# A change to a kernel

A Trainium2 kernel in raw Bass. Each change is traced through the code before it is run; then its result is given, and at the end why.

## The inputs

From the reference program:

~~~python
kernel_name = 'mk_adj_ffn_d1_adj_r2_494dba'
_drawn_inputs = setup_inputs
def setup_inputs(seed: int=0):
    np.random.seed(seed)
    _w = jnp.asarray
    def _rec_inputs():
        import jax
        import jax.numpy as jnp
        _gk = jax.random.key(seed)
        x = -0.0002928 + 1 * jax.random.normal(jax.random.fold_in(_gk, 1), (32, 256, 256), jnp.float32)
        _a = jax.random.bernoulli(jax.random.fold_in(_gk, 2), 0.0625, (32, 256, 256))
        adj = _a.astype(jnp.int32)
        return (x, adj)
    x, adj = _rec_inputs()
    def _L0_gnn_setup():
        import jax, jax.numpy as jnp
        import numpy as np
        NEG_SLOPE = 0.2
        key = jax.random.key(seed)
        k1, k2, k3, k4, k5 = jax.random.split(key, 5)
        B, N, H = (8, 512, 256)
        node_features = jax.random.normal(k1, (B, N, H), dtype=jnp.float32)
        adjacency_matrix = jax.random.randint(k2, (B, N, N), 0, 2, dtype=jnp.int32)
        scale = 1.0 / np.sqrt(2 * H)
        attn_w_src = jax.random.uniform(k3, (H,), jnp.float32, -scale, scale)
        attn_w_dst = jax.random.uniform(k4, (H,), jnp.float32, -scale, scale)
        attn_b = jax.random.uniform(k5, (1,), jnp.float32, -scale, scale)
        return {'node_features': node_features, 'adjacency_matrix': adjacency_matrix, 'attn_w_src': attn_w_src, 'attn_w_dst': attn_w_dst, 'attn_b': attn_b}
    _L0_gnn_all = _L0_gnn_setup()
    _L0_gnn_in = {k: v for k, v in _L0_gnn_all.items() if k in ('attn_w_src', 'attn_w_dst', 'attn_b')}
    del _L0_gnn_all
    def _L0_ffn_setup():
        import jax, jax.numpy as jnp
        import numpy as np
        H = 256
        FF = 4 * H
        E = 8
        K = 2
        B, S = (4, 2048)
        key = jax.random.key(seed)
        ks = jax.random.split(key, 4)
        s = 0.02
        return {'x': jax.random.normal(ks[0], (B, S, H), dtype=jnp.float32), 'Wg': jax.random.normal(ks[1], (H, E), dtype=jnp.float32) * s, 'bg': jnp.zeros((E,), dtype=jnp.float32), 'W1': jax.random.normal(ks[2], (E, H, FF), dtype=jnp.float32) * s, 'b1': jnp.zeros((E, FF), dtype=jnp.float32), 'W2': jax.random.normal(ks[3], (E, FF, H), dtype=jnp.float32) * s, 'b2': jnp.zeros((E, H), dtype=jnp.float32)}
    _L0_ffn_all = _L0_ffn_setup()
    _L0_ffn_in = {k: v for k, v in _L0_ffn_all.items() if k in ('Wg', 'bg', 'W1', 'b1', 'W2', 'b2')}
    del _L0_ffn_all
    return {'x': x, 'adj': adj, 'L0_gnn_attn_w_src': _L0_gnn_in['attn_w_src'], 'L0_gnn_attn_w_dst': _L0_gnn_in['attn_w_dst'], 'L0_gnn_attn_b': _L0_gnn_in['attn_b'], 'L0_ffn_Wg': _L0_ffn_in['Wg'], 'L0_ffn_bg': _L0_ffn_in['bg'], 'L0_ffn_W1': _L0_ffn_in['W1'], 'L0_ffn_b1': _L0_ffn_in['b1'], 'L0_ffn_W2': _L0_ffn_in['W2'], 'L0_ffn_b2': _L0_ffn_in['b2']}
def setup_inputs(seed=0):
    import zlib
    import numpy as np
    out = dict(_drawn_inputs(seed))
    spreads = {'L0_ffn_bg': (0.0, 0.1), 'L0_ffn_b1': (0.0, 0.35), 'L0_ffn_b2': (0.0, 0.1)}
    factors = {}
    for name, (base, spread) in spreads.items():
        noise = np.random.default_rng([zlib.crc32(name.encode()), seed]).standard_normal(out[name].shape)
        drawn = base * np.exp(spread * noise) if base else spread * noise
        out[name] = jnp.asarray(drawn.astype(out[name].dtype))
    for name, factor in factors.items():
        out[name] = (out[name] * factor).astype(out[name].dtype)
    return out
~~~

## The kernel

This version passes the check below. Parts that the changes do not touch are left out, as marked.

~~~python
from contextlib import ExitStack
import concourse.bass as bass
from concourse import mybir
F32 = mybir.dt.float32
F16 = mybir.dt.float16
BF16 = mybir.dt.bfloat16
I32 = mybir.dt.int32
ALU = mybir.AluOpType
ACT = mybir.ActivationFunctionType
AX = mybir.AxisListType
P = 128
GRAPHS = 32
N = 256
H = 256
E = 8
FF = 1024
RB = N // P
KT = H // P
FT = FF // P
TOKENS = GRAPHS * N
# ... lines 21 to 26 left out
WORDS = H + 4
EPS = 1e-5
SLOPE = 0.2
BIG = 1e30
WSCALE = 256.0
U = 8
BATCH = 4
COLS = BATCH * RB
HALF = KT * FF
STAGES = 45
class At:
    def __init__(self, unit, m, o):
        self.unit, self.m, self.o = unit, m, o
        self.i = unit * m + o
    def back(self, n):
        return At(self.unit, self.m, self.o - n)
    def slot(self, n):
        return self.o % n
    def turn(self, n):
        return (self.unit // n) * self.m + self.o // n
    def within(self, n):
        return not isinstance(self.i, int) or 0 <= self.i < n
    def past(self, n):
        return not isinstance(self.i, int) or self.i >= n
def capped(value, n):
    return min(value, n) if isinstance(value, int) else value
def build_gat_moe(nc, x, adj, w_src, w_dst, attn_b, w_gate, b_gate, w1, b1, w2, b2, out):
# ... lines 54 to 60 left out
    with ctx:
        def sb(name, shape, dt):
            return ctx.enter_context(nc.sbuf_tensor(name, shape, dt))[tuple(slice(0, n) for n in shape)]
        def sem(name):
            return ctx.enter_context(nc.semaphore(name))
        ctx.enter_context(nc.allow_non_contiguous_dma(reason="a few small vectors"))
        ctx.enter_context(nc.allow_low_precision(reason="places are whole numbers below 2^24"))
        W = sb("W", [P, E * 4 * HALF], F16)
# ... lines 69 to 88 left out
        rowbuf = row_region[:, :].rearrange("p (c w) -> p c w", w=WORDS)
# ... lines 90 to 109 left out
        before = sb("before", [P, P], BF16)
        minus_eye = sb("minus_eye", [P, RB, N], F32)
        rank = sb("rank", [P, COLS, E], F32)
# ... lines 113 to 133 left out
        ad = [sb(f"ad{i}", [P, RB, 2], F32) for i in range(2)]
        rmax = sb("rmax", [P, RB], F32)
        rz = sb("rz", [P, RB], F32)
        rm = sb("rm", [P, RB], F32)
        ebias = [sb(f"ebias{i}", [P, 2, RB], F32) for i in range(2)]
        rinv = sb("rinv", [P, RB], F32)
        lg = sb("lg", [P, COLS, E], F32)
        lg2 = sb("lg2", [P, COLS, E], F32)
        hit = sb("hit", [P, COLS, E], F32)
        first = sb("first", [P, COLS, E], F32)
        second = sb("second", [P, COLS, E], F32)
        top1 = sb("top1", [P, COLS], F32)
        top2 = sb("top2", [P, COLS], F32)
        rank1 = sb("rank1", [P, COLS], F32)
        rank2 = sb("rank2", [P, COLS], F32)
        sel = sb("sel", [P, COLS, E], BF16)
# ... lines 150 to 156 stand in the diff
        cnt_i = sb("cnt_i", [P, E], I32)
        tiles_i = sb("tiles_i", [P, E], I32)
        tiles_f = sb("tiles_f", [P, E], F32)
        tile_end = sb("tile_end", [P, E], F32)
        coef = sb("coef", [P, E + 1], F32)
        past = e1_both[:, 0:TILES * (E + 1)].rearrange("p (t e) -> p t e", e=E + 1)
# ... lines 163 to 165 left out
        region_end = sb("region_end", [P, E], I32)
        tile_expert = sb("tile_expert", [P, TILES], I32)
        tile_base = sb("tile_base", [P, TILES], I32)
        bank = [ctx.enter_context(nc.psum_tensor(f"bank{i}", [P, 512], F32)) for i in range(4)]
        o_ps = ctx.enter_context(nc.psum_tensor("o_ps", [P, RB, 512], F32))
        bank += [None, None] + [ctx.enter_context(nc.psum_tensor(f"bank{i}", [P, 512], F32)) for i in (6, 7)]
        nfT_ps = bank[0][:, :].rearrange("p (k n) -> p k n", k=KT)
        s_ps = bank[1][:, :].rearrange("p (r n) -> p r n", r=RB)
        probsT_ps = bank[2][:, :].rearrange("p (j n) -> p j n", j=RB)
# ... lines 175 to 181 stand in the diff
        xT_ps = bank[0][:, :].rearrange("p (k n) -> p k n", k=KT)
        h_ps = [bank[1], bank[2], bank[3], bank[6]]
        h_ps = [b[:, :].rearrange("p (f n) -> p f n", f=2) for b in h_ps]
        y_ps = [o_ps[:, i, :].rearrange("p (s h) -> p s h", s=SUB) for i in range(2)]
# ... lines 186 to 204 left out
        ad_ready = sem("ad_ready")
        ad_copied = sem("ad_copied")
        diag_ready = sem("diag_ready")
        mask_ready = sem("mask_ready")
        scores_ready = sem("scores_ready")
        rowmax_steps = sem("rowmax_steps")
        exp_ready = sem("exp_ready")
# ... lines 212 to 220 left out
        logits_copied = sem("logits_copied")
        choose_steps = sem("choose_steps")
        prefix_ready = sem("prefix_ready")
        gate_exp = sem("gate_exp")
        rows_free = sem("rows_free")
        place_steps = sem("place_steps")
# ... lines 227 to 248 left out
        CHOOSE = 13
        PLACE = 12
# ... lines 251 to 262 left out
        def steps(eng, step):
# ... lines 264 to 274 left out
        def _(sp):
# ... lines 276 to 312 left out
            sp.dma_start(b2_sb[:, :, :].rearrange("p e h -> p (e h)"),
                         b2.rearrange("(a e) h -> a (e h)", a=1).to_broadcast((P, E * H))).then_inc(vectors_in, 16)
            def tick(k):
# ... lines 316 to 320 left out
                if isinstance(k.i, int) and k.i == U - 1:
# ... lines 322 to 324 left out
                    sp.dma_start(out[TOKENS:TOKENS + TRASH, :], template[:, 0, 0:H]).then_inc(trash_zeroed, 16)
# ... lines 326 to 358 left out
        def _(pool):
            done = [0]
            def const(ins):
                done[0] += 1
                ins.then_inc(const_steps, 1)
                pool.wait_ge(const_steps, done[0])
# ... lines 365 to 413 left out
            def root2(g):
                if g.within(GRAPHS):
# ... lines 416 to 419 left out
                    nc.gpsimd.tensor_tensor(var2[:, :], mv2[g.slot(2)][:, :, 1], eps[:, :], ALU.add)\
# ... lines 421 to 427 left out
            def scatter(g):
                if g.within(GRAPHS):
                    pool.wait_ge(xn_ready, 2 * (g.i + 1))
                    pool.wait_ge(place_steps, PLACE * (g.turn(BATCH) + 1))
                    settle(pool, "pool")
                    for r in range(RB):
                        c = RB * g.slot(8) + r
                        for places in (slot_1, slot_2):
# ... lines 436 to 449 stand in the diff
                pool.wait_ge(s, 16 * GRAPHS // 4)
            pool.wait_ge(trash_zeroed, 16)
            def step(t):
                v = t.back(2)
                if v.within(TILES):
# ... lines 455 to 457 left out
                    for s in range(SUB):
                        nc.gpsimd.indirect_dma_start(
                            out, bass.IndirectOffsetOnAxis(ap=place_tok[v.slot(2)][:, s:s + 1], axis=0),
                            yout[v.slot(2)][:, s, :], None, compute_op=ALU.add).then_inc(added, 16)
                        pool.wait_ge(added, 16 * (SUB * v.i + s + 1))
                        settle(pool, "pool")
                if t.within(TILES):
                    pool.wait_ge(xr_in[t.slot(2)], 16 * (t.turn(2) + 1))
                    settle(pool, "pool")
                    nc.gpsimd.tensor_copy(place_tok[t.slot(2)][:, :], xr[t.slot(2)][:, :, H].bitcast(I32))\
                        .then_inc(tok_copied, 1)
            steps(pool, step)
        @block.scalar
        def _(sc):
            nc_act = nc.scalar.activation
            def exps(g):
                if g.within(GRAPHS):
                    sc.wait_ge(rowmax_steps, 5 * (g.i + 1))
                    if g.past(2):
                        sc.wait_ge(probs_turned, g.i - 1)
                    for r in range(RB):
                        nc_act(e1[g.slot(2)][:, r, :], s_ps[:, r, :], ACT.Exp,
                               bias=ebias[g.slot(2)][:, 0, r:r + 1]).then_inc(exp_ready, 1)
                        nc_act(e2[g.slot(2)][:, r, :], s_ps[:, r, :], ACT.Exp,
                               bias=ebias[g.slot(2)][:, 1, r:r + 1], scale=SLOPE).then_inc(exp_ready, 1)
# ... lines 483 to 497 left out
            def copy_probsT(g):
                if g.within(GRAPHS):
                    sc.wait_ge(probs_turned, g.i + 1)
                    if g.past(2):
                        sc.wait_ge(attn_ready, g.i - 1)
                    nc_act(probsT[g.slot(2)], probsT_ps, ACT.Copy).then_inc(probsT_ready, 1)
            def normalise2(g):
                if g.within(GRAPHS):
                    sc.wait_ge(shift2_ready, g.i + 1)
                    sc.wait_ge(rows_free, g.i + 1)
                    p = g.slot(2)
                    for r in range(RB):
                        nc_act(rowbuf[:, RB * g.slot(8) + r, 0:H], x2[g.slot(4)][:, r, :], ACT.Identity,
                               bias=shift2[p][:, r:r + 1], scale=rstd2[p][:, r:r + 1]).then_inc(xn_ready, 1)
            def copy_xnT(g):
                if g.within(GRAPHS):
                    sc.wait_ge(xnT_ready, g.i + 1)
                    if g.past(2):
                        sc.wait_ge(logits_ready, g.i - 1)
                    nc_act(xnT[g.slot(2)], xnT_ps, ACT.Copy).then_inc(xnT_copied, 1)
            def gate(b):
                sc.wait_ge(choose_steps, CHOOSE * (b + 1))
                nc_act(gate_e[:, :], gate_e[:, :], ACT.Exp).then_inc(gate_exp, 1)
            def split_hi(q):
                sc.wait_ge(w_in[q % 2], 16 * (q // 2 + 1))
                if q // 2 >= 4:
                    sc.wait_ge(plan_steps, PLAN)
                    for s in x2_stored:
                        sc.wait_ge(s, 16 * GRAPHS // 4)
# ... lines 527 to 541 stand in the diff
            ticks(sc, tick)
            for q in range(4):
                split_hi(q)
            def x_hi(t):
# ... lines 546 to 550 left out
            def silu(t):
                if t.within(TILES):
                    e = sc.value_load(tile_expert[0:1, bass.ds(t.i, 1)], min_val=0, max_val=E - 1)
                    for j in range(4):
# ... lines 555 to 558 left out
                        for f in range(2):
                            ins = nc_act(act[j % 2][:, f, :], h_ps[j][:, f, :], ACT.Silu,
                                         bias=b1T[:, bass.ds(e * FT + 2 * j + f, 1)], scale=1.0 / WSCALE)
                        ins.then_inc(silu_ready, 1)
# ... lines 563 to 573 left out
            nc_act(gate_e[:, 0:1], ones[:, 0:1], ACT.Silu).then_inc(passed["act"], 1)
            x_hi(At(2, 0, 0))
            def step(t):
                weigh(t.back(2))
                silu(t)
                x_hi(t.back(-1))
# ... lines 580 to 582 left out
            steps(sc, step)
        @block.vector
        def _(dve):
# ... lines 586 to 590 left out
            v.tensor_copy(ad_bias[:, :, 0], attn_b_sb[:, 0:1].to_broadcast((P, RB))).then_inc(vconst_done, 1)
# ... lines 592 to 595 left out
            def stats1(g):
                if g.within(GRAPHS):
                    dve.wait_ge(x_in[g.slot(8)], 16 * (g.turn(8) + 1))
                    if g.past(1):
# ... lines 600 to 605 stand in the diff
                    settle(dve, "dve")
                    for r in range(RB):
                        v.bn_aggr(mv1[g.slot(2)][:, r, :], stat1[:, r, :]).then_inc(stats1_steps, 1)
            def stats2(g):
                if g.within(GRAPHS):
                    dve.wait_ge(x2_steps, 3 * (g.i + 1))
                    if g.past(1):
# ... lines 613 to 618 stand in the diff
                    settle(dve, "dve")
                    for r in range(RB):
                        v.bn_aggr(mv2[g.slot(2)][:, r, :], stat2[:, r, :]).then_inc(stats2_steps, 1)
            def shifts1(g):
                if g.within(GRAPHS):
                    dve.wait_ge(root1_steps, 2 * (g.i + 1))
                    if g.past(2):
                        dve.wait_ge(nf_ready, 2 * (g.i - 1))
                    p = g.slot(2)
                    v.scalar_tensor_tensor(out=shift1[p][:, :], in0=mv1[p][:, :, 0], scalar=-1.0, in1=rstd1[p][:, :],
                                           op0=ALU.mult, op1=ALU.mult).then_inc(shift1_ready, 1)
            def shifts2(g):
                if g.within(GRAPHS):
                    dve.wait_ge(root2_steps, 2 * (g.i + 1))
                    if g.past(2):
                        dve.wait_ge(xn_ready, 2 * (g.i - 1))
                    p = g.slot(2)
                    v.scalar_tensor_tensor(out=shift2[p][:, :], in0=mv2[p][:, :, 0], scalar=-1.0, in1=rstd2[p][:, :],
                                           op0=ALU.mult, op1=ALU.mult).then_inc(shift2_ready, 1)
            def mask(g):
                if g.within(GRAPHS):
                    dve.wait_ge(adj_in[g.slot(4)], 16 * (g.turn(4) + 1))
                    if g.past(2):
                        dve.wait_ge(scores_ready, g.i - 1)
                    v.tensor_tensor(noedge[g.slot(2)], adjb[g.slot(4)], minus_eye[:, :, :], ALU.is_equal)\
                        .then_inc(mask_ready, 1)
            def copy_ad(g):
                if g.within(GRAPHS):
                    dve.wait_ge(ad_ready, g.i + 1)
                    v.tensor_tensor(ad[g.slot(2)][:, :, :], ad_ps, ad_bias[:, :, :], ALU.add).then_inc(ad_copied, 1)
            def spread(g):
                if g.within(GRAPHS):
                    dve.wait_ge(ad_copied, g.i + 1)
                    if g.past(2):
                        dve.wait_ge(scores_ready, g.i - 1)
                    v.tensor_tensor(diag[g.slot(2)], ident[:, :].unsqueeze(1).to_broadcast((P, RB, P)),
# ... lines 655 to 679 stand in the diff
                    p = g.slot(2)
                    v.tensor_tensor(e1[p], e1[p], e2[p], ALU.max).then_inc(probs_ready, 1)
            def residual(g):
                if g.within(GRAPHS):
                    dve.wait_ge(attn_ready, g.i + 1)
# ... lines 685 to 694 stand in the diff
                                               in1=xb[g.slot(8)][:, r, :], op0=ALU.mult, op1=ALU.add)\
                            .then_inc(x2_steps, 1)
            def copy_logits(g):
                if g.within(GRAPHS):
                    dve.wait_ge(logits_ready, g.i + 1)
                    c = RB * g.slot(BATCH)
                    v.tensor_tensor(lg[:, c:c + RB, :], lg_ps, bg_sb[:, :, :], ALU.add).then_inc(logits_copied, 1)
# ... lines 702 to 772 stand in the diff
                n[0] += 1
                ins.then_inc(plan_steps, 1)
                dve.wait_ge(plan_steps, n[0])
            def over_tiles(a, width):
                return a.unsqueeze(1).to_broadcast((P, TILES, width))
            link(v.tensor_copy(region_end[:, :], free_at[:, :]))
            link(v.tensor_tensor(tiles_f[:, :], free_at[:, :], coef[:, 0:E], ALU.subtract))
            link(v.tensor_scalar(cnt_i[:, :], tiles_f[:, :], float(TILE - 1), None, ALU.add))
            link(v.tensor_scalar(tiles_i[:, :], cnt_i[:, :], TILE.bit_length() - 1, None, ALU.logical_shift_right))
            link(v.tensor_scalar(tiles_f[:, :], tiles_i[:, :], 1.0, None, ALU.max))
            link(v.tensor_tensor_scan(tile_end[:, :], ones[:, 0:E], tiles_f[:, :], 0.0, ALU.mult, ALU.add))
            link(v.tensor_tensor(tiles_f[:, :], tile_end[:, :], tiles_f[:, :], ALU.subtract))
            link(v.scalar_tensor_tensor(out=coef[:, 0:E], in0=tiles_f[:, :], scalar=-float(TILE), in1=coef[:, 0:E],
                                        op0=ALU.mult, op1=ALU.add))
            link(v.memset(coef[:, E:E + 1], 1e6))
            link(v.tensor_tensor(past[:, :, 0:E], over_tiles(tile_end[:, :], E),
                                 tile_no[:, :].unsqueeze(2).to_broadcast((P, TILES, E)), ALU.is_le))
            link(v.tensor_reduce(tile_e[:, :], past[:, :, 0:E], AX.X, ALU.add))
            link(v.tensor_scalar(tile_rank[:, :], tile_e[:, :], -1.0, float(E), ALU.mult, ALU.add))
            link(v.tensor_scalar(tile_expert[:, :], tile_e[:, :], float(E - 1), None, ALU.min))
            link(v.tensor_tensor(past[:, :, :], over_tiles(expert_no[:, :], E + 1),
                                 tile_e[:, :].unsqueeze(2).to_broadcast((P, TILES, E + 1)), ALU.is_equal))
# ... lines 795 to 800 left out
            def split_lo(q):
                dve.wait_ge(w_hi, q + 1)
                a = w_at(q // 2, 2 * (q % 2))
                v.scalar_tensor_tensor(out=W[:, a + HALF:a + 2 * HALF], in0=stage[q % 2][:, :], scalar=WSCALE,
                                       in1=W[:, a:a + HALF], op0=ALU.mult, op1=ALU.subtract).then_inc(w_lo, 1)
# ... lines 806 to 824 left out
            def sum_up(t):
                if t.within(TILES):
# ... lines 827 to 830 left out
                    v.scalar_tensor_tensor(out=ysum[t.slot(2)][:, :, :], in0=y_ps[t.slot(2)], scalar=1.0 / WSCALE,
                                           in1=b2_sb[:, bass.ds(e, 1), :].to_broadcast((P, SUB, H)),
                                           op0=ALU.mult, op1=ALU.add).then_inc(ysum_ready, 1)
            def weights(t):
                if t.within(TILES):
                    r = xr[t.slot(2)]
                    dve.wait_ge(xr_in[t.slot(2)], 16 * (t.turn(2) + 1))
# ... lines 838 to 858 left out
        def _(pe):
# ... lines 860 to 863 left out
            def turn_nf(g):
                if g.within(GRAPHS):
# ... lines 866 to 868 left out
                    for r in range(RB):
                        for k in range(KT):
                            ins = tp(nfT_ps[:, k, r * P:(r + 1) * P], nf[g.slot(4)][:, r, k * P:(k + 1) * P],
                                     ident[:, :])
                    ins.then_inc(nfT_ready, 1)
            def attend(g):
                if g.within(GRAPHS):
# ... lines 876 to 878 left out
                    for r in range(RB):
                        for j in range(RB):
                            ins = mm(o_ps[:, r, 0:H + 1], probsT[g.slot(2)][:, j, r * P:(r + 1) * P],
                                     nf[g.slot(4)][:, j, 0:H + 1], start=(j == 0), stop=(j == RB - 1))
                    ins.then_inc(attn_ready, 1)
            def node_scores(g):
                if g.within(GRAPHS):
# ... lines 886 to 891 stand in the diff
                                     start=(k == 0), stop=(k == KT - 1))
                    ins.then_inc(ad_ready, 1)
            def edge_scores(g):
                if g.within(GRAPHS):
                    pe.wait_ge(diag_ready, g.i + 1)
                    pe.wait_ge(mask_ready, g.i + 1)
                    if g.past(1):
                        pe.wait_ge(exp_ready, 4 * g.i)
                    for j in range(RB):
                        mm(s_ps[:, :, j * P:(j + 1) * P], ones[:, :],
                           diag[g.slot(2)][:, j, :].unsqueeze(1).to_broadcast((P, RB, P)), start=(j == 0), stop=False)
                    mm(s_ps, minus_big[:, :], noedge[g.slot(2)], start=False, stop=True).then_inc(scores_ready, 1)
            def turn_probs(g):
                if g.within(GRAPHS):
                    pe.wait_ge(probs_ready, g.i + 1)
                    if g.past(1):
                        pe.wait_ge(probsT_ready, g.i)
                    for r in range(RB):
                        for j in range(RB):
                            ins = tp(probsT_ps[:, j, r * P:(r + 1) * P], e1[g.slot(2)][:, r, j * P:(j + 1) * P],
                                     ident[:, :])
                    ins.then_inc(probs_turned, 1)
            def turn_xn(g):
                if g.within(GRAPHS):
                    pe.wait_ge(xn_ready, 2 * (g.i + 1))
                    if g.past(1):
                        pe.wait_ge(xnT_copied, g.i)
                    for r in range(RB):
                        for k in range(KT):
                            ins = tp(xnT_ps[:, k, r * P:(r + 1) * P],
                                     rowbuf[:, RB * g.slot(8) + r, k * P:(k + 1) * P], ident[:, :])
                    ins.then_inc(xnT_ready, 1)
# ... lines 924 to 941 stand in the diff
                       sel[:, c:c + 1, :].to_broadcast((P, COLS - 1 - c, E)), start=False, stop=(c == COLS - 2))
                for c in range(COLS):
                    ins = mm(tot_ps, ones_bf[:, :], sel[:, c, :], start=(c == 0), stop=(c == COLS - 1))
                ins.then_inc(prefix_ready, 1)
# ... lines 946 to 958 stand in the diff
                if t.within(TILES):
                    pe.wait_ge(xr_in[t.slot(2)], 16 * (t.turn(2) + 1))
                    if t.past(1):
                        pe.wait_ge(xT_lo, t.i)
                    for s in range(SUB):
                        for k in range(KT):
                            ins = tp(xT_ps[:, k, s * P:(s + 1) * P], xr[t.slot(2)][:, s, k * P:(k + 1) * P],
                                     ident[:, :])
                    ins.then_inc(xT_ready, 1)
            def hidden(t):
                if t.within(TILES):
# ... lines 970 to 973 left out
                    for j in range(4):
# ... lines 975 to 977 left out
                        for f in (2 * j, 2 * j + 1):
                            n = 0
                            for k in range(KT):
                                for part, xT in ((0, xTh), (0, xTl), (1, xTh)):
                                    at = (part * HALF + k * FF + f * P)
                                    ins = mm(h_ps[j][:, f % 2, :], W[:, bass.ds(e * (4 * HALF) + at, P)],
                                             xT[t.slot(2)][:, k, :], start=(n == 0), stop=(n == 5))
                                    n += 1
                        ins.then_inc(hidden_ready, 1)
            def result(t):
                if t.within(TILES):
# ... lines 989 to 993 left out
                    for s in range(SUB):
                        n = 0
                        for f in range(FT):
                            for src, part in ((hi, 2), (lo, 2), (hi, 3)):
                                at = part * HALF + f * H
                                ins = mm(y_ps[t.slot(2)][:, s, :], src[:, f, s * P:(s + 1) * P],
                                         W[:, bass.ds(e * (4 * HALF) + at, H)], start=(n == 0), stop=(n == 3 * FT - 1))
                                n += 1
                    ins.then_inc(y_ready, 1)
# ... lines 1003 to 1026 left out
~~~

## The check

Each version is built for the chip and then run in the instruction-level simulator with its race detector on. The run must end, and the outputs must be finite and agree with the reference within bounds. A version can fail by a data race, a semaphore race, a deadlock, NaN or inf, wrong values, a read of memory that it has not written, or a refusal by the build. The simulator fills memory that was never written with NaN and refuses most reads of bytes that still belong to an earlier tile.

## Change 1, to the kernel above

~~~diff
--- before.py
+++ after.py
@@ -150,7 +150,7 @@
         gate_e = sb("gate_e", [P, COLS], F32)
         gate_w1 = sb("gate_w1", [P, COLS], F32)
         slot_f = sb("slot_f", [P, COLS, E], F32)
-        slot_s = sb("slot_s", [P, COLS, E], F32)
+        slot_s = [sb(f"slot_s{i}", [P, COLS, E], F32) for i in range(2)]
         slot_1 = sb("slot_1", [P, 2 * COLS], I32)
         slot_2 = sb("slot_2", [P, 2 * COLS], I32)
         free_at = sb("free_at", [P, E], F32)
@@ -175,7 +175,7 @@
         xnT_ps = bank[6][:, :].rearrange("p (k n) -> p k n", k=KT)
         small = bank[7]
         ad_ps = small[:, 0:RB * 2].rearrange("p (r a) -> p r a", r=RB)
-        lg_ps = bank[3][:, 0:RB * E].rearrange("p (r e) -> p r e", r=RB)
+        lg_ps = small[:, 16:16 + RB * E].rearrange("p (r e) -> p r e", r=RB)
         pre_ps = bank[3][:, 64:64 + COLS * E].rearrange("p (c e) -> p c e", c=COLS)
         tot_ps = bank[3][:, 128:128 + E]
         b1T_ps = small[:, 256:256 + E * FT]
@@ -436,14 +436,14 @@
                             nc.gpsimd.indirect_dma_start(rows, bass.IndirectOffsetOnAxis(ap=places[:, c:c + 1], axis=0),
                                                          rowbuf[:, c, :], None).then_inc(scatter_done[g.slot(8)], 16)
             def free(g):
-                if g.within(GRAPHS):
+                if g.within(GRAPHS - 8):
                     pool.wait_ge(scatter_done[g.slot(8)], 64 * (g.turn(8) + 1))
                     pool.sem_inc(rows_free, 1)
             def tick(k):
+                free(k.back(14))
+                root2(k.back(6))
                 scatter(k.back(13))
                 root1(k)
-                root2(k.back(5))
-                free(k.back(13))
             pool.sem_inc(rows_free, 8)
             ticks(pool, tick)
             for i, s in enumerate(x2_stored):
@@ -527,15 +527,15 @@
                 a = w_at(q // 2, 2 * (q % 2))
                 nc_act(W[:, a:a + HALF], stage[q % 2][:, :], ACT.Copy, scale=WSCALE).then_inc(w_hi, 1)
             def tick(k):
-                normalise2(k.back(6))
                 normalise(k.back(1))
                 exps(k.back(3))
+                b = k.back(12)
+                if k.o % BATCH == 0 and b.within(GRAPHS):
+                    gate(b.turn(BATCH))
                 copy_probsT(k.back(4))
                 copy_nfT(k.back(1))
-                copy_xnT(k.back(6))
-                b = k.back(11)
-                if k.o % BATCH == 3 and b.within(GRAPHS):
-                    gate(b.turn(BATCH))
+                copy_xnT(k.back(7))
+                normalise2(k.back(6))
             sc.wait_ge(const_steps, 3)
             nc_act(gate_e[:, 0:1], ones[:, 0:1], ACT.Exp).then_inc(passed["act"], 1)
             sc.wait_ge(passed["act"], 1)
@@ -600,6 +600,7 @@
                         dve.wait_ge(stats1_steps, 4 * g.i)
                     for r in range(RB):
                         v.bn_stats(stat1[:, r, :], xb[g.slot(8)][:, r, :]).then_inc(stats1_steps, 1)
+                    yield
                     dve.wait_ge(stats1_steps, 4 * g.i + 2)
                     if g.past(2):
                         dve.wait_ge(shift1_ready, g.i - 1)
@@ -613,6 +614,7 @@
                         dve.wait_ge(stats2_steps, 4 * g.i)
                     for r in range(RB):
                         v.bn_stats(stat2[:, r, :], x2[g.slot(4)][:, r, :]).then_inc(stats2_steps, 1)
+                    yield
                     dve.wait_ge(stats2_steps, 4 * g.i + 2)
                     if g.past(2):
                         dve.wait_ge(shift2_ready, g.i - 1)
@@ -655,25 +657,27 @@
                                     ad[g.slot(2)][:, :, 1:2].to_broadcast((P, RB, P)), ALU.mult)\
                         .then_inc(diag_ready, 1)
             def row_max(g):
-                if not g.within(GRAPHS):
-                    return
-                n = [0]
-                def link(ins):
-                    n[0] += 1
-                    ins.then_inc(rowmax_steps, 1)
-                    dve.wait_ge(rowmax_steps, 5 * g.i + n[0])
-                a = ad[g.slot(2)][:, :, 0]
-                dve.wait_ge(ad_copied, g.i + 1)
-                dve.wait_ge(scores_ready, g.i + 1)
-                link(v.tensor_reduce(rmax[:, :], s_ps, AX.X, ALU.max))
-                link(v.tensor_tensor(rz[:, :], rmax[:, :], a, ALU.add))
-                link(v.scalar_tensor_tensor(out=rm[:, :], in0=rz[:, :], scalar=SLOPE, in1=rz[:, :],
-                                            op0=ALU.mult, op1=ALU.max))
-                if g.past(2):
-                    dve.wait_ge(exp_ready, 4 * (g.i - 1))
-                link(v.tensor_tensor(ebias[g.slot(2)][:, 0, :], a, rm[:, :], ALU.subtract))
-                link(v.scalar_tensor_tensor(out=ebias[g.slot(2)][:, 1, :], in0=a, scalar=SLOPE, in1=rm[:, :],
-                                            op0=ALU.mult, op1=ALU.subtract))
+                if g.within(GRAPHS):
+                    a = ad[g.slot(2)][:, :, 0]
+                    done = 5 * g.i
+                    dve.wait_ge(ad_copied, g.i + 1)
+                    dve.wait_ge(scores_ready, g.i + 1)
+                    v.tensor_reduce(rmax[:, :], s_ps, AX.X, ALU.max).then_inc(rowmax_steps, 1)
+                    yield
+                    dve.wait_ge(rowmax_steps, done + 1)
+                    v.tensor_tensor(rz[:, :], rmax[:, :], a, ALU.add).then_inc(rowmax_steps, 1)
+                    yield
+                    dve.wait_ge(rowmax_steps, done + 2)
+                    v.scalar_tensor_tensor(out=rm[:, :], in0=rz[:, :], scalar=SLOPE, in1=rz[:, :],
+                                           op0=ALU.mult, op1=ALU.max).then_inc(rowmax_steps, 1)
+                    yield
+                    dve.wait_ge(rowmax_steps, done + 3)
+                    if g.past(2):
+                        dve.wait_ge(exp_ready, 4 * (g.i - 1))
+                    v.tensor_tensor(ebias[g.slot(2)][:, 0, :], a, rm[:, :], ALU.subtract)\
+                        .then_inc(rowmax_steps, 1)
+                    v.scalar_tensor_tensor(out=ebias[g.slot(2)][:, 1, :], in0=a, scalar=SLOPE, in1=rm[:, :],
+                                           op0=ALU.mult, op1=ALU.subtract).then_inc(rowmax_steps, 1)
             def join(g):
                 if g.within(GRAPHS):
                     dve.wait_ge(exp_ready, 4 * (g.i + 1))
@@ -685,10 +689,10 @@
                     if g.past(1):
                         dve.wait_ge(x2_steps, 3 * g.i)
                     v.reciprocal(rinv[:, :], o_ps[:, :, H]).then_inc(x2_steps, 1)
+                    yield
                     dve.wait_ge(x2_steps, 3 * g.i + 1)
                     if g.past(4):
                         dve.wait_ge(x2_stored[g.slot(4)], 16 * g.turn(4))
-                    if g.past(4):
                         dve.wait_ge(xn_ready, 2 * (g.i - 3))
                     for r in range(RB):
                         v.scalar_tensor_tensor(out=x2[g.slot(4)][:, r, :], in0=o_ps[:, r, 0:H], scalar=rinv[:, r:r + 1],
@@ -702,71 +706,118 @@
             def over_experts(a):
                 return a.unsqueeze(2).to_broadcast((P, COLS, E))
             def choose(b):
-                n = [0]
-                def link(ins):
-                    n[0] += 1
-                    ins.then_inc(choose_steps, 1)
-                    dve.wait_ge(choose_steps, CHOOSE * b + n[0])
+                flat = lambda t: t[:, :, :].rearrange("p c e -> p (c e)")
+                done = CHOOSE * b
                 dve.wait_ge(logits_copied, BATCH * (b + 1))
-                link(v.tensor_reduce(top1[:, :], lg[:, :, :], AX.X, ALU.max))
-                link(v.tensor_tensor(hit[:, :, :], lg[:, :, :], over_experts(top1[:, :]), ALU.is_equal))
-                link(v.tensor_tensor(hit[:, :, :], hit[:, :, :], rank[:, :, :], ALU.mult))
-                link(v.tensor_reduce(rank1[:, :], hit[:, :, :], AX.X, ALU.max))
-                link(v.tensor_tensor(first[:, :, :], rank[:, :, :], over_experts(rank1[:, :]), ALU.is_equal))
-                link(v.scalar_tensor_tensor(out=lg2[:, :, :].rearrange("p c e -> p (c e)"),
-                                            in0=first[:, :, :].rearrange("p c e -> p (c e)"), scalar=-BIG,
-                                            in1=lg[:, :, :].rearrange("p c e -> p (c e)"),
-                                            op0=ALU.mult, op1=ALU.add))
-                link(v.tensor_reduce(top2[:, :], lg2[:, :, :], AX.X, ALU.max))
-                link(v.tensor_tensor(hit[:, :, :], lg2[:, :, :], over_experts(top2[:, :]), ALU.is_equal))
-                link(v.tensor_tensor(hit[:, :, :], hit[:, :, :], rank[:, :, :], ALU.mult))
-                link(v.tensor_reduce(rank2[:, :], hit[:, :, :], AX.X, ALU.max))
-                link(v.tensor_tensor(second[:, :, :], rank[:, :, :], over_experts(rank2[:, :]), ALU.is_equal))
-                link(v.tensor_tensor(sel[:, :, :], first[:, :, :], second[:, :, :], ALU.add))
-                link(v.tensor_tensor(gate_e[:, :], top2[:, :], top1[:, :], ALU.subtract))
-                assert n[0] == CHOOSE, n
+                v.tensor_reduce(top1[:, :], lg[:, :, :], AX.X, ALU.max).then_inc(choose_steps, 1)
+                yield
+                dve.wait_ge(choose_steps, done + 1)
+                v.tensor_tensor(hit[:, :, :], lg[:, :, :], over_experts(top1[:, :]), ALU.is_equal)\
+                    .then_inc(choose_steps, 1)
+                yield
+                dve.wait_ge(choose_steps, done + 2)
+                v.tensor_tensor(hit[:, :, :], hit[:, :, :], rank[:, :, :], ALU.mult).then_inc(choose_steps, 1)
+                yield
+                dve.wait_ge(choose_steps, done + 3)
+                v.tensor_reduce(rank1[:, :], hit[:, :, :], AX.X, ALU.max).then_inc(choose_steps, 1)
+                yield
+                dve.wait_ge(choose_steps, done + 4)
+                v.tensor_tensor(first[:, :, :], rank[:, :, :], over_experts(rank1[:, :]), ALU.is_equal)\
+                    .then_inc(choose_steps, 1)
+                yield
+                dve.wait_ge(choose_steps, done + 5)
+                v.scalar_tensor_tensor(out=flat(lg2), in0=flat(first), scalar=-BIG, in1=flat(lg),
+                                       op0=ALU.mult, op1=ALU.add).then_inc(choose_steps, 1)
+                yield
+                dve.wait_ge(choose_steps, done + 6)
+                v.tensor_reduce(top2[:, :], lg2[:, :, :], AX.X, ALU.max).then_inc(choose_steps, 1)
+                yield
+                dve.wait_ge(choose_steps, done + 7)
+                v.tensor_tensor(hit[:, :, :], lg2[:, :, :], over_experts(top2[:, :]), ALU.is_equal)\
+                    .then_inc(choose_steps, 1)
+                yield
+                dve.wait_ge(choose_steps, done + 8)
+                v.tensor_tensor(hit[:, :, :], hit[:, :, :], rank[:, :, :], ALU.mult).then_inc(choose_steps, 1)
+                yield
+                dve.wait_ge(choose_steps, done + 9)
+                v.tensor_reduce(rank2[:, :], hit[:, :, :], AX.X, ALU.max).then_inc(choose_steps, 1)
+                yield
+                dve.wait_ge(choose_steps, done + 10)
+                v.tensor_tensor(second[:, :, :], rank[:, :, :], over_experts(rank2[:, :]), ALU.is_equal)\
+                    .then_inc(choose_steps, 1)
+                v.tensor_tensor(gate_e[:, :], top2[:, :], top1[:, :], ALU.subtract).then_inc(choose_steps, 1)
+                yield
+                dve.wait_ge(choose_steps, done + 12)
+                v.tensor_tensor(sel[:, :, :], first[:, :, :], second[:, :, :], ALU.add).then_inc(choose_steps, 1)
             def place(b, half):
-                n = [0]
-                def link(ins):
-                    n[0] += 1
-                    ins.then_inc(place_steps, 1)
-                    dve.wait_ge(place_steps, PLACE * b + n[0])
                 mine = slice(half * COLS, (half + 1) * COLS)
+                done = PLACE * b
+                def after(n):
+                    dve.wait_ge(place_steps, done + n)
+                dve.wait_ge(prefix_ready, b + 1)
+                dve.wait_ge(choose_steps, CHOOSE * (b + 1))
+                v.tensor_tensor(slot_f[:, :, :], pre_ps, free_at[:, :].unsqueeze(1).to_broadcast((P, COLS, E)),
+                                ALU.add).then_inc(place_steps, 1)
                 dve.wait_ge(gate_exp, b + 1)
-                dve.wait_ge(prefix_ready, b + 1)
-                link(v.tensor_tensor(slot_f[:, :, :], pre_ps, free_at[:, :].unsqueeze(1).to_broadcast((P, COLS, E)),
-                                     ALU.add))
-                link(v.tensor_tensor(free_at[:, :], tot_ps, free_at[:, :], ALU.add))
-                link(v.tensor_tensor(slot_s[:, :, :], slot_f[:, :, :], first[:, :, :], ALU.mult))
-                link(v.tensor_reduce(slot_1[:, mine], slot_s[:, :, :], AX.X, ALU.add))
-                link(v.tensor_tensor(slot_s[:, :, :], slot_f[:, :, :], second[:, :, :], ALU.mult))
-                link(v.tensor_reduce(slot_2[:, mine], slot_s[:, :, :], AX.X, ALU.add))
-                link(v.tensor_copy(rowbuf[:, mine, H + 3], rank1[:, :]))
-                link(v.tensor_scalar(gate_w1[:, :], gate_e[:, :], 1.0, None, ALU.add))
-                link(v.reciprocal(gate_w1[:, :], gate_w1[:, :]))
-                link(v.tensor_tensor(rowbuf[:, mine, H + 1], gate_e[:, :], gate_w1[:, :], ALU.mult))
-                link(v.tensor_tensor(rowbuf[:, mine, H + 2], gate_w1[:, :], rowbuf[:, mine, H + 1], ALU.subtract))
-                link(v.tensor_scalar(rowbuf[:, mine, H].bitcast(I32), rowbuf[:, mine, H].bitcast(I32),
-                                     2 * BATCH * N, None, ALU.add))
-                assert n[0] == PLACE, n
+                v.tensor_scalar(gate_w1[:, :], gate_e[:, :], 1.0, None, ALU.add).then_inc(place_steps, 1)
+                after(1)
+                v.tensor_tensor(slot_s[0][:, :, :], slot_f[:, :, :], first[:, :, :], ALU.mult)\
+                    .then_inc(place_steps, 1)
+                v.tensor_tensor(slot_s[1][:, :, :], slot_f[:, :, :], second[:, :, :], ALU.mult)\
+                    .then_inc(place_steps, 1)
+                after(2)
+                v.reciprocal(gate_w1[:, :], gate_w1[:, :]).then_inc(place_steps, 1)
+                after(4)
+                v.tensor_reduce(slot_1[:, mine], slot_s[0][:, :, :], AX.X, ALU.add).then_inc(place_steps, 1)
+                v.tensor_reduce(slot_2[:, mine], slot_s[1][:, :, :], AX.X, ALU.add).then_inc(place_steps, 1)
+                after(5)
+                v.tensor_tensor(rowbuf[:, mine, H + 1], gate_e[:, :], gate_w1[:, :], ALU.mult)\
+                    .then_inc(place_steps, 1)
+                v.tensor_tensor(free_at[:, :], tot_ps, free_at[:, :], ALU.add).then_inc(place_steps, 1)
+                v.tensor_copy(rowbuf[:, mine, H + 3], rank1[:, :]).then_inc(place_steps, 1)
+                v.tensor_scalar(rowbuf[:, mine, H].bitcast(I32), rowbuf[:, mine, H].bitcast(I32),
+                                2 * BATCH * N, None, ALU.add).then_inc(place_steps, 1)
+                after(8)
+                v.tensor_tensor(rowbuf[:, mine, H + 2], gate_w1[:, :], rowbuf[:, mine, H + 1], ALU.subtract)\
+                    .then_inc(place_steps, 1)
+                after(PLACE)
+            def go_on(steps):
+                next(steps, None)
             def tick(k):
+                b = k.back(11)
+                choice = choose(b.turn(BATCH)) if k.o % BATCH == 3 and b.within(GRAPHS) else iter(())
+                peak, first_norm = row_max(k.back(3)), stats1(k)
+                second_norm, sum_up_x2 = stats2(k.back(5)), residual(k.back(5))
+                shifts1(k.back(1))
+                go_on(peak)
+                go_on(first_norm)
+                go_on(peak)
+                copy_ad(k.back(2))
+                go_on(peak)
+                copy_logits(k.back(8))
+                go_on(first_norm)
+                go_on(peak)
+                go_on(choice)
+                go_on(sum_up_x2)
+                go_on(choice)
+                spread(k.back(2))
+                go_on(choice)
+                go_on(sum_up_x2)
+                go_on(choice)
                 shifts2(k.back(6))
-                shifts1(k.back(1))
-                row_max(k.back(3))
-                copy_ad(k.back(2))
-                spread(k.back(2))
+                go_on(choice)
+                mask(k.back(1))
+                go_on(choice)
+                go_on(second_norm)
+                go_on(choice)
+                join(k.back(3))
+                go_on(choice)
+                go_on(second_norm)
+                for _ in choice:
+                    pass
                 b = k.back(12)
                 if k.o % BATCH == 0 and b.within(GRAPHS):
                     place(b.turn(BATCH), (b.o // BATCH) % 2)
-                copy_logits(k.back(7))
-                residual(k.back(5))
-                stats2(k.back(5))
-                stats1(k)
-                mask(k.back(1))
-                join(k.back(3))
-                b = k.back(10)
-                if k.o % BATCH == 2 and b.within(GRAPHS):
-                    choose(b.turn(BATCH))
             ticks(dve, tick)
             n = [0]
             def link(ins):
@@ -886,6 +937,8 @@
                     pe.wait_ge(nfT_copied, g.i + 1)
                     if g.past(1):
                         pe.wait_ge(ad_copied, g.i)
+                    if g.past(7):
+                        pe.wait_ge(logits_copied, g.i - 6)
                     for r in range(RB):
                         for k in range(KT):
                             ins = mm(ad_ps[:, r, :], nfT[g.slot(2)][:, k, r * P:(r + 1) * P], w_sd[:, k, :],
@@ -924,18 +977,16 @@
             def gate_logits(g):
                 if g.within(GRAPHS):
                     pe.wait_ge(xnT_copied, g.i + 1)
+                    pe.wait_ge(ad_copied, capped(g.i + 6, GRAPHS))
                     if g.past(1):
                         pe.wait_ge(logits_copied, g.i)
-                    if g.o % BATCH == 1 and g.past(4):
-                        pe.wait_ge(place_steps, PLACE * g.turn(BATCH))
                     for r in range(RB):
                         for k in range(KT):
                             ins = mm(lg_ps[:, r, :], xnT[g.slot(2)][:, k, r * P:(r + 1) * P], wg_sb[:, k, :],
                                      start=(k == 0), stop=(k == KT - 1))
                     ins.then_inc(logits_ready, 1)
             def count(b):
-                pe.wait_ge(logits_copied, capped(BATCH * b + BATCH + 1, GRAPHS))
-                pe.wait_ge(choose_steps, CHOOSE * b + 12)
+                pe.wait_ge(choose_steps, CHOOSE * (b + 1))
                 mm(pre_ps, before[:, :], sel[:, :, :], start=True, stop=False)
                 for c in range(COLS - 1):
                     mm(pre_ps[:, c + 1:COLS, :], ones_bf[:, :],
@@ -946,13 +997,13 @@
             def tick(k):
                 attend(k.back(5))
                 node_scores(k.back(2))
-                gate_logits(k.back(7))
                 turn_probs(k.back(4))
                 turn_nf(k.back(1))
-                turn_xn(k.back(6))
+                gate_logits(k.back(8))
+                turn_xn(k.back(7))
                 edge_scores(k.back(2))
-                b = k.back(11)
-                if k.o % BATCH == 3 and b.within(GRAPHS):
+                b = k.back(12)
+                if k.o % BATCH == 0 and b.within(GRAPHS):
                     count(b.turn(BATCH))
             ticks(pe, tick)
             def turn_x(t):
~~~

### Trace

1. Hunks in order.
 - `slot_s` becomes two [P, 8, 8] F32 buffers (256 B more per partition).
 - `lg_ps` moves from bank 3 to `small` (bank 7), columns 16–31.
 - Pool: `free` covers g < 24; `free(k-14)`, `root2(k-6)`, `scatter(k-13)`, `root1(k)`.
 - Scalar: `gate` moves to k % 4 == 0 with b = k-12; `copy_xnT(k-7)`; `normalise2(k-6)` goes last.
 - Vector: `stats1`, `stats2`, `row_max`, `residual` and `choose` become generators; `place` is reordered; `tick` interleaves them, with `copy_logits(k-8)`.
 - PE: `node_scores` gains a `logits_copied` wait; `gate_logits` gains an `ad_copied` wait and loses a `place_steps` wait; `count` loses its `logits_copied` wait; `gate_logits(k-8)`, `turn_xn(k-7)`, `count` at b = k-12.

2. `slot_s`. Both halves are written in `place` (steps 3 and 4) before the reductions read them behind `after(4)`. No other printed use of the old name remains.

3. Bank 7 layout. `ad_ps` takes columns 0–3, `lg_ps` 16–31, `b1T_ps` 256–319. The bytes are disjoint, but it is one 2 KiB bank on all 128 partitions. The Trainium skill's PSUM page states that two engines on one bank × quadrant collide even at disjoint columns. So each PE write to `lg_ps` must be ordered against each Vector read of `ad_ps`, and the reverse. Each accumulation group here runs to its end before the next start on the in-order PE, so bit clearing does no harm; only the collision is in question.

4. Direction one: `node_scores` writes while `copy_logits` reads. `node_scores(g)` runs in PE tick g+2. The last earlier `gate_logits` ran in tick g+1, on graph g-7. Its copy is counted by `logits_copied` ≥ g-6, exactly what `pe.wait_ge(logits_copied, g.i - 6)` asks when `g.past(7)`. For g = 7: the wait is for 1, so graph 0's logits are out. For g = 31: 25, so graphs 0–24. Closed.

5. Direction two: `gate_logits` writes while `copy_ad` reads. `gate_logits(g)` runs in PE tick g+8, after `node_scores(k.back(2))` of that same tick, on graph g+6. To have graph g+6's copy finished, `ad_copied` must reach g+7. The line is `pe.wait_ge(ad_copied, capped(g.i + 6, GRAPHS))`. First trip, g = 0, tick 8: `node_scores(6)` has written `ad_ps`, and the wait asks for 6, meaning graphs 0–5. The copy of graph 6 is not included. Middle trip, g = 16: node graph 22, wait 22, graphs 0–21. At g = 25, node graph 31, the wait is 31, again one short. From g = 26 the wait is 32 and no later ad copy exists.

6. Does another wait order `copy_ad(6)` before `gate_logits(0)`? In PE tick 8 the instructions ahead are `attend(3)`, `node_scores(6)`, `turn_probs(4)`, `turn_nf(7)`.
 - `node_scores(6)` waits for `ad_copied` 6, graphs 0–5.
 - `turn_probs(4)` waits for `probs_ready` 5, from `join(4)` in Vector tick 7.
 - `turn_nf(7)` has its waits at lines left out; the producer, `normalise(7)`, opens Scalar tick 8 and can lean on `shifts1(7)`, which Vector tick 8 issues first, ahead of `copy_ad(6)`.
 - `gate_logits(0)` itself waits for `xnT_copied` 1, from Scalar tick 7.
 For later g its `logits_copied` wait covers a copy of the previous tick. In the printed lines nothing on which PE depends comes after `copy_ad(k-2)` in Vector tick k.

7. Might `copy_ad(6)` instead be forced after `gate_logits(0)`? It waits only for `ad_ready` 7, which fires when `node_scores(6)` ends. The Vector work ahead of it (`row_max(5)`, `stats1(8)`) needs nothing from `gate_logits(0)`; `copy_logits(0)` comes later in the tick. Neither order is enforced. Vector may read `ad_ps` of graph 6 in bank 7 while PE writes `lg_ps` of graph 0 there.

8. Bank 3 with the removed waits. `count(b)` waits for `choose_steps` 13(b+1). `choose(b+1)` follows `place(b)` on Vector, and `place` ends with `after(PLACE)`, so the reads of `pre_ps` and `tot_ps` are complete before `count(b+1)` writes. `lg_ps` no longer lies there, so the removed `place_steps` and `logits_copied` waits have no remaining object.

9. Counts. `choose`: steps 1–10, `second` 11, `gate_e` 12, `sel` 13; `sel` waits for done+12. `place`: `slot_f` 1, `gate_w1` 2, `slot_s` 3–4, reciprocal 5, reductions 6–7, H+1 8, `free_at` 9, H+3 10, H 11, H+2 12. `after(8)` covers H+1 and the reciprocal. `free_at` is written after step 1, already waited on. Both match 13 and 12.

10. Generators. `row_max` has three yields and four `go_on(peak)` calls; `stats1`, `stats2` and `residual` have one yield and two calls each; `choice` is drained by the loop. `stats2`'s first part comes after both parts of `residual` in the tick.

11. Deadlock. `rows_free` reaches 8 + 24 = 32, enough for `normalise2(31)`. For graph g, `normalise2` at tick g+6 needs `free(g-8)`, in Pool tick g+6 ahead of everything else there, whose scatter was issued at tick g+5. `gate` and `place` at tick b+12 follow `choose` at b+11. `copy_logits(k-8)` meets `gate_logits(k-8)` in PE tick k, whose inputs come from earlier Vector work. No cycle appears in the printed lines.

12. `slot_1` halves alternate by batch. `choose(b+2)` needs logits of graph 4b+11, hence rows freed through scatter 4b+3, so `place(b+2)` cannot overwrite places still being used.

13. Ranking: steps 5–7 leave an unordered PE write and Vector read in bank 7 from tick 8 onward, because the wait is one graph short. The values stay plausible and waits are satisfiable, so the expected first failure is a race report of PSUM bank conflict. The residual doubt is whether the detector needs real overlap in time, and the unseen `turn_nf` waits.

Verdict before the run: it fails with a data race (chance of passing: 12 in 100).

### Result

The version failed with a data race.

~~~text
PsumBankConflict: PSUM bank conflict (core 0): PE WRITE(bank7) and the earlier DVE READ(bank7) both use PSUM bank 7, partitions 0-31, and nothing orders them: the earlier instruction is DVE instruction #121 and engine PE is only synchronized with DVE instructions through #116.
Prior Instruction I-3951 : DVE TensorTensor wait:S[ad_ready]>=7 out=[dt.float32@ad0_set:[[4, 128], [1, 4]]] in=[dt.float32@bank7_set:[[512, 128], [1, 4]], dt.float32@ad_bias_set:[[4, 128], [1, 4]]] op=AluOpType.add  update:S[ad_copied]++1
Current Instruction I-6423 :  PE Matmult wait:S[ad_copied]>=6 out=[dt.float32@bank7_set+16:[[512, 128], [1, 8]]] in=[dt.float32@wg_sb_set:[[16, 128], [1, 8]], dt.float32@W_set+30736:[[32768, 128], [1, 128]]] start_tensor_calc=True stop_tensor_calc=False tile_size=(128, 128) tile_position=(0, 0) 
~~~

## Trying a fix

Step 5 found this: the DVE read of bank 7 waiting for `ad_ready` 7 is `copy_ad(6)`, #121. The PE write at column 16 is `gate_logits(0)`, whose `ad_copied` 6 covers DVE only through #116. The wait must be one graph higher, at the same cap.

~~~diff
--- before.py
+++ after.py
@@ -978,5 +978,5 @@
                 if g.within(GRAPHS):
                     pe.wait_ge(xnT_copied, g.i + 1)
-                    pe.wait_ge(ad_copied, capped(g.i + 6, GRAPHS))
+                    pe.wait_ge(ad_copied, capped(g.i + 7, GRAPHS))
                     if g.past(1):
                         pe.wait_ge(logits_copied, g.i)
~~~

Graph g+6 is the last whose scores PE has written, so g+7 copies cover every earlier read; the cap of 32 is right from g = 25. `copy_ad(g+6)` needs only `node_scores(g+6)`, already issued, and earlier Vector work, so no cycle appears. The reverse wait is exact, and `count(7)` covers the last logits copy. Left-out waits, or a fault in the reordered chains that this one hid, remain the risk. Chance of passing: 86 in 100.

The patched version passed the check.

The run confirms that an `ad_copied` wait of g+7 orders the reported pair and that no deadlock follows; the patched version was not run on a chip. The patch cures the fault. With PE's order in the tick kept, the count is exact up to g = 25. PE now holds `gate_logits(g)`, and the work behind it in its queue, until `copy_ad(g+6)` is done. One sentence of the try is wrong: `ad_copied` 6 by itself reaches only `copy_ad(5)`, in Vector tick 7. #116, five instructions before `copy_ad(6)`, is `shifts1(7)` by the printed order of Vector tick 8, so PE's knowledge of it comes from another wait, most likely through `normalise(7)` and the left-out waits of `turn_nf(7)`. The reverse wait in `node_scores` was already right, and no other printed place needs mending.

## Why change 1 failed

The deciding rule, in the message and the Trainium skill's PSUM page, is that two engines on one bank and quadrant need ordering even at disjoint columns. Before the change `lg_ps` lay in bank 3, so in the printed tick code only `ad_ps` used bank 7, and `pe.wait_ge(ad_copied, g.i)` before each new scores write was enough.

On a chip, accesses that overlap raise `PSUM_COLLISION` and the read mostly returns wrong data, so harm is possible; not run there.

The trace in hindsight. Step 5 decided it, with "The copy of graph 6 is not included", and step 7 holds too. The last sentence of step 6 is too wide as worded: `edge_scores(k-2)` waits for `diag_ready` from `spread(k-2)`, which comes after `copy_ad(k-2)` in Vector tick k. It stands after `gate_logits` in PE's tick, so it does not order the pair and the conclusion holds. Step 6 rested partly on the left-out waits of `turn_nf`; the message settles that they do not help. The doubt in step 13 about needing overlap in time is settled too: the report says "nothing orders them" and calls the read earlier. The failing run left the later checks of steps 8 to 12 open; the patched version keeps those lines as they were and passes, which agrees with them, as it does with the reverse direction closed in step 4.

To carry over. When an operand moves into a PSUM bank and quadrant that another engine also accesses, compute for each write which graph the latest other write there belongs to. Then check that some chain of waits orders that graph's copy against the new write, in both directions; where one wait on a count of copies does it, the count must be that graph's index plus one.
